# A change to a kernel

A Trainium2 kernel in raw Bass. Each change is traced through the code before it is run; then its result is given, and at the end why.

## The inputs

The reference program's inputs, by name, type and shape:

~~~text
x: float32 [1250, 1024]
src: int32 [21250]
dst: int32 [21250]
edge_type_8: int32 [21250]
edge_weight: float32 [21250]
L0_gnn_wenc: float32 [500, 1024]
L0_gnn_benc: float32 [500]
L0_gnn_wdec: float32 [1024, 500]
L0_gnn_bdec: float32 [1024]
L0_gnn_conv_weight: float32 [500, 500]
L0_gnn_lin_weight: float32 [500, 500]
L0_ffn_w1: float32 [4, 1024, 512]
L0_ffn_b1: float32 [4, 512]
L0_ffn_w2: float32 [4, 512, 1024]
L0_ffn_b2: float32 [4, 1024]
L0_ffn_wr: float32 [1024, 4]
L0_ffn_br: float32 [4]
L1_gnn_weight: float32 [8, 1024, 1024]
L1_gnn_root: float32 [1024, 1024]
L1_gnn_bias: float32 [1024]
L1_gnn_w_gate: float32 [2048, 1024]
L1_gnn_b_gate: float32 [1024]
L1_ffn_gate_w: float32 [8, 1024]
L1_ffn_gate_b: float32 [8]
L1_ffn_expert_bias: float32 [8]
L1_ffn_w1: float32 [8, 1024, 512]
L1_ffn_b1: float32 [8, 512]
L1_ffn_w2: float32 [8, 512, 1024]
L1_ffn_b2: float32 [8, 1024]
~~~

## The kernel

This version passes the check below. Parts that the changes do not touch are left out, as marked.

~~~python
from contextlib import ExitStack
import concourse.bass as bass
import numpy as np
from concourse import mybir
F32 = mybir.dt.float32
F32R = mybir.dt.float32r
BF16 = mybir.dt.bfloat16
I32 = mybir.dt.int32
U32 = mybir.dt.uint32
ALU = mybir.AluOpType
ACT = mybir.ActivationFunctionType
AX = mybir.AxisListType
P = 128
N_NODES = 1250
D = 1024
NT = -(-N_NODES // P)
NPAD = NT * P
LAST = N_NODES - (NT - 1) * P
KD = D // P
# ... lines 20 to 31 left out
SLOTS = 2 * PAIRS
# ... lines 33 to 46 left out
UNIT_END = [slots_before(j, NT) + CHANGE for j in range(3)]
assert SLOTS % RING == 0 and slots_before(3, NT) + END == SLOTS
REL = 8
# ... lines 50 to 55 stand in the diff
TSLOTS = (N_NODES + E1 * (P - 1)) // P
TTURNS = (TSLOTS - 3) // 2
TCOLS = TSLOTS + 1
# ... lines 59 to 63 left out
TOKG = [(0, 512), (512, 512), (1024, 256)]
ESLOTS = (TOP0 * N_NODES + E0 * (P - 1)) // P
# ... lines 66 to 86 left out
T_LN4 = T_U + 2 * NT
T_SLOT = T_LN4
A_ENC = 0
# ... lines 90 to 96 stand in the diff
V_PRE0 = V_ROUTE + 1
V_LIST0 = V_PRE0 + 1
V_ROOT = V_LIST0 + 1
# ... lines 100 to 107 left out
HT = NT // 2
A_REL = A_Y + 2 * NT
# ... lines 110 to 124 left out
def build(nc, a, out):
    ctx = ExitStack()
    with ctx:
        def sb(name, shape, dt=F32):
# ... lines 129 to 152 left out
        def place(name, region, shape, dt=F32, skip=0):
            return nc.alloc_sbuf_tensor_at(name, shape, dt, offset=at[region] + 4 * skip)
        X = place("X", "x", [P, NT, D])
        XT = place("XT", "xt", [P, KD, NPAD])
# ... lines 157 to 159 left out
        rows_h2 = XT[:].rearrange("p k n -> p (k n)")[:, 0:RING0 * EMBP].rearrange("p (b n) -> p b n", n=EMBP)
        XN = place("XN", "xn", [P, 2, D])
# ... lines 162 to 164 left out
        pair0 = place("pair0", "xt", [P, NT, D])
        pair1 = place("pair1", "u", [P, NT, D])
        ln2_rows = place("ln2_rows", "u", [P, NT, D])
        exp_raw = [place(f"exp_raw{i}", r, [P, 8, HALF], skip=8 * HALF) for i, r in enumerate(("xt", "u"))]
        exp_tail = [place(f"exp_tail{h}", r, [P, KH, HALF], skip=16 * HALF) for h, r in enumerate(("xt", "u"))]
        exp_w = place("exp_w", "xt", [P, 3, 20, HALF], F32R)
        exp_x = place("exp_x", "os", [P, 3, 2, KH, P], F32R)
        exp_rows = [place(f"exp_rows{b}", "xn", [P, D], skip=b * D) for b in range(2)]
        exp_h = place("exp_h", "hot", [P, HID])
        exp_hT = [place(f"exp_hT{b}", r, [P, KH, P], skip=n) for b, (r, n) in enumerate((("hot", HID), ("lists", 0)))]
# ... lines 175 to 182 stand in the diff
        c_kept = place("c_kept", "xt", [P, D], skip=16 * HALF)
        b2_rows = place("b2_rows", "xt", [E0, D], skip=16 * HALF + D)
        wh = place("wh", "w", [P, 8, HALF], F32R)
# ... lines 186 to 195 left out
        c21 = [place(f"c21_{b}", r, [P, HALF], skip=n) for b, (r, n) in enumerate((("hot", 0), ("hot", HALF), ("lists", 0)))]
# ... lines 197 to 200 left out
        score_rows = place("score_rows", "os", [8, NPAD])
# ... lines 202 to 253 left out
        iota_free = sb("iota_free", [P, SLOTS])
        iota_part = sb("iota_part", [P, 1])
        ident = sb("ident", [P, P])
        before = sb("before", [P, P])
# ... lines 258 to 272 left out
        hot = XN[:, 0, :].rearrange("p (c n) -> p c n", n=P)
# ... lines 274 to 283 left out
        bg_up = sb("bg_up", [P, 2, E0 * KH])
        w_route = sb("w_route", [P, KD, E0])
        b_route = sb("b_route", [P, E0])
        w_route2 = sb("w_route2", [P, KD, E1])
        b_route2 = sb("b_route2", [P, 2, E1])
        logits = sb("logits", [P, NT, 8])
        top = sb("top", [P, NT, 8])
        top_at = sb("top_at", [P, NT, 8], U32)
        top_f = sb("top_f", [P, NT, 8])
        gsm = sb("gsm", [P, 6, NT])
        pair_lane_oh = place("pair_lane_oh", "xn", [P, PT, P], F32R)
# ... lines 295 to 302 left out
        pair_key, pair_pos, pair_lane, pair_slot, pair_far, pair_tmp, pair_id, pair_k = (
# ... lines 304 to 309 left out
        exp_list = sb("exp_list", [P, ESLOTS], I32)
# ... lines 311 to 354 left out
        a_bank, v_bank, t_bank = banks[0:2], banks[2:4], banks[4:6]
        sum_bank = [banks[2], banks[3], banks[6], banks[7]]
        list_bank = banks[6]
        x4_bank, route_bank, scores4 = banks[6:8], banks[0], banks[1]
# ... lines 359 to 388 left out
        stats_ready, std_ready, xn_ready = sem("stats_ready"), sem("std_ready"), sem("xn_ready")
        t_full, t_read = sem("t_full"), sem("t_read")
        a_full, a_read = sem("a_full"), sem("a_read")
        v_full, v_read = sem("v_full"), sem("v_read")
# ... lines 393 to 403 left out
        gelu_b_ready, exp_piece_free, exp_wl_ready, exp_put1_done = map(sem, ("gelu_b_ready", "exp_piece_free", "exp_wl_ready", "exp_put1_done"))
        gate_exp_in, gate_exp_ready = sem("gate_exp_in"), sem("gate_exp_ready")
        (exp_w_in,) = sems(E0, "exp_w_in")
        pair_perm_ready, exp_list_ready, exp_at_ready = map(sem, ("pair_perm_ready", "exp_list_ready", "exp_at_ready"))
        exp_x_full, exp_xT_ready, exp_up_full, exp_h_ready = map(sem, ("exp_x_full", "exp_xT_ready", "exp_up_full", "exp_h_ready"))
# ... lines 409 to 441 left out
        exp_hb_ready, exp_hh_ready, exp_hl_ready, exp_wh_ready, c_keep_ready = agg_zero, consts_ready, scatter_ready, gelu_b_ready, list_ready
        stage_out = [(exp_h_out, 16 * (ESLOTS - ESLOTS // 2)), (b2_in, 16)]
        quad_in = dict(zip((11, 21, 12, 22), exp_w_in))
        part_in = x_in[0]
        a21_moved, A21 = iota_done, 5
        unit_last_in, UNIT_LAST = bias_in, 16
# ... lines 448 to 455 stand in the diff
            return quad_in[q], 48 + 16 * r
        def u2_free(i, r, n):
            return u2_out[i][0], u2_out[i][1] + 16 * (2 * (r - 1) + n)
# ... lines 459 to 472 left out
        def exp_rows_here(s):
            return rows_in[s % 2], SUM_ROWS[s % 2] + 16 * (s // 2 + 1)
# ... lines 475 to 496 left out
        def _(sp):
# ... lines 498 to 500 left out
            for i in range(2):
                lo, hi = (0, 4) if i == 0 else (4, NT - 1)
                sp.dma_start(X[:, lo:hi, :], tiles[:, lo:hi, :]).then_inc(x_in[i], 16)
            sp.wait_ge(pad_zero, 1)
            sp.dma_start(X[0:LAST, NT - 1, :], a["x"][(NT - 1) * P:N_NODES, :]).then_inc(x_in[2], 16)
# ... lines 506 to 526 left out
            sp.wait_ge(a_full, A_H2)
# ... lines 528 to 548 left out
            for m in range(NT):
                sp.wait_ge(xn_ready, NT + m + 1)
                sp.dma_start(xn_dram[m * P:(m + 1) * P, :], ln2_rows[:, m, :]).then_inc(xn_stored, 16)
# ... lines 552 to 558 stand in the diff
            sp.wait_ge(exp_wl_ready, 8)
            first_weights(3, raw[:])
            second_weights(0, tails)
# ... lines 562 to 568 left out
            for s in range(2, ESLOTS):
# ... lines 570 to 578 left out
                if s == ONE_EXPERT + 3:
                    sp.wait_ge(c_part_ready, E0)
# ... lines 581 to 596 left out
            for m in range(NT):
                sp.wait_ge(x_tile_ready, 2 * NT + m + 1)
                sp.dma_start(x3_dram[m * P:(m + 1) * P, :], X[:, m, :]).then_inc(x3_stored, 16)
# ... lines 600 to 614 left out
            for i in range(HT):
                sp.wait_ge(sl_ready, SL_READY + i + 1)
                sp.dma_start(s_dram[:, :, i, :].rearrange("j p n -> p j n"), stage[i % 2][:].bitcast(F32).rearrange("p j k n -> p j (k n)")).then_inc(stage_out[i % 2][0], 16)
                if i == 2:
                    sp.wait_ge(a_full, A_REL)
# ... lines 620 to 626 left out
            for r in range(1, REL):
# ... lines 628 to 636 left out
                sp.wait_ge(a_full, full_at(r, M7) + HT)
                lower_left_from(s_dram[2:4], part_in)
                sp.wait_ge(wl_ready, pieces_at(r, M5) + 5)
                if more:
# ... lines 641 to 643 left out
                    sp.wait_ge(a_full, full_at(r, M3) + HT)
# ... lines 645 to 647 left out
            sp.wait_ge(a_full, full_at(REL - 1, M3) + HT)
            lower_left_from(a21_dram, a21_moved)
            bottom = [a["L1_gnn_w_gate"][D:2 * D, h * HALF:(h + 1) * HALF] for h in range(2)]
            top = [a["L1_gnn_w_gate"][0:D, h * HALF:(h + 1) * HALF] for h in range(2)]
            def next_unit(j, src):
# ... lines 653 to 656 left out
                sp.wait_ge(v_full, V_ROOT + j * NT)
# ... lines 658 to 661 left out
            for j in range(2):
                sp.wait_ge(v_full, V_ROOT + 3 * NT + 2 * j + 6)
                for h in range(2):
                    rows = slice(4 * j * P, 4 * (j + 1) * P)
                    sp.dma_start(gate_raw[h][:, 4 * j:4 * j + 4, :], wide(top[h][rows, :])).then_inc(parts_in[2 * h + j], 16)
            for k in range(2):
                sp.wait_ge(gate0_out[k], 16 * NT)
            def store_x4(m):
                sp.dma_start(x3_dram[m * P:(m + 1) * P, :], X[:, m, :]).then_inc(x4_stored, 16)
# ... lines 671 to 683 left out
            def weights(new, loads, arrived):
                sp.sem_inc(sp_turn, 1)
# ... lines 686 to 688 left out
                with sp.Else():
                    sp.sem_inc(arrived, 16 * len(loads))
            def slot_words(s):
                at = slice(s, s + 1) if isinstance(s, int) else bass.ds(s, 1)
                return (sp.value_load(slot_exp[0:1, at], min_val=0, max_val=E1 - 1),
                        sp.value_load(slot_new[0:1, at], min_val=0, max_val=1))
# ... lines 695 to 712 left out
            sp.wait_ge(slot_exp_ready, 1)
            e, new = slot_words(1)
            load_w1(e, new, 1)
# ... lines 716 to 735 stand in the diff
            pool.wait_ge(pad_zero, 1)
            pool.iota(iota_free[:], [[1, SLOTS]], base=0, channel_multiplier=0,
                      allow_small_or_imprecise_dtypes=True).then_inc(iota_done, 1)
# ... lines 739 to 745 left out
            pool.memset(ident[:], 0.0).then_inc(iota_done, 1)
            pool.wait_ge(iota_done, 4)
            pool.affine_select(out=ident[:], in_=ident[:], compare_op=ALU.not_equal, fill=1.0, base=0,
# ... lines 749 to 765 left out
            def gather_expert(s):
                pool.indirect_dma_start(exp_rows[s % 2][:], None, xn_dram, bass.IndirectOffsetOnAxis(ap=exp_list[:, s:s + 1], axis=0)
                                        ).then_inc(exp_rows_in[s % 2], 16)
            def put_expert(s):
                pool.wait_ge(exp_out_ready, 2 * s + 2)
                pool.indirect_dma_start(pair_rows, bass.IndirectOffsetOnAxis(ap=exp_put[:, s:s + 1], axis=0), exp_out[s % 2][:], None,
# ... lines 772 to 779 stand in the diff
            for s in range(ESLOTS):
                put_expert(s)
            pool.wait_ge(inv_stored, 16)
            pool.wait_ge(a_full, A_Y + 1)
            inv_rows = inv_dram.rearrange("n (r o) -> (n r) o", o=1)
            with pool.Fori(0, SLOTS // RING) as i:
                pool.tensor_copy(at_ring[:, 0, :], l_inv_at[:, bass.ds(RING * i, RING)]).then_inc(at_ready, 1)
                pool.wait_ge(at_ready, i + 1)
                pool.sem_inc(issued, 1)
# ... lines 789 to 793 left out
                pool.sem_inc(issued, 1)
                pool.tensor_copy(l_inv[:, bass.ds(RING * i, RING)], inv_ring[:, :]).then_inc(inv_kept, 1)
                pool.wait_ge(inv_kept, i + 1)
                pool.sem_inc(issued, 1)
            pool.sem_inc(inv_listed, 1)
            pool.wait_ge(bias_u_in, 16)
            pool.wait_ge(x3_stored, 16 * NT)
            pool.wait_ge(a_full, full_at(REL - 1, M5) + HT)
# ... lines 802 to 829 left out
            pool.sem_inc(tok_out_free, 2)
            for s in range(TSLOTS):
# ... lines 832 to 840 left out
                if s >= 2:
                    pool.wait_ge(out_done[s % 2], 16 * (s // 2))
                    pool.sem_inc(tok_out_free, 1)
# ... lines 844 to 848 left out
        def _(pe):
            mm = nc.tensor.matmul
            pe.sem_inc(slot_summed, RING0)
# ... lines 852 to 865 left out
            mm(v_bank[0][:, 16:16 + NT], ones[:], pre[:, 1, :], start=True, stop=True).then_inc(v_full, 1)
# ... lines 867 to 883 left out
            for g, (lo, n) in enumerate(TOKG):
                pe.wait_ge(t_read, T_LN1 + 2 * min(NT, (lo + n) // P))
                for c in range(KE):
                    q = A_ENC + g * KE + c
                    if q >= 2:
                        pe.wait_ge(a_read, q - 1)
                    for k in range(KD):
                        last = mm(a_bank[q % 2][:, 0:n], w[:, k, c * P:(c + 1) * P], XT[:, k, lo:lo + n],
                                  start=(k == 0), stop=(k == KD - 1))
                        if k == KD - 1:
                            last.then_inc(a_full, 1)
# ... lines 895 to 899 left out
            pe.wait_ge(a_read, last_enc)
            w = unit(UNIT_CONVLIN)
            def from_h(base, k0, tiles=range(NT), between=lambda: None):
                for m in tiles:
                    q = base + m
                    pe.wait_ge(a_read, q - 1)
                    for k in range(KE):
                        last = mm(a_bank[q % 2][:], hT[:, k, m * P:(m + 1) * P], w[:, k0 + k, :],
                                  start=(k == 0), stop=(k == KE - 1))
                        if k == KE - 1:
                            last.then_inc(a_full, 1)
# ... lines 911 to 913 left out
            for s in range(SLOTS):
# ... lines 915 to 921 left out
                mm(sum_bank[s % 4][:, 0:EMBC], hot[:, s % RING, :], rows_h2[:, s % RING0, 0:EMBC], start=True, stop=True).then_inc(slot_summed, 1)
            def transpose_agg(m):
                transpose4(T_AGG + m, [agg[:, m, c * P:(c + 1) * P] for c in range(KE)])
            def decode(m):
                pe.wait_ge(t_read, T_AGG + m + 1)
                for h in range(2):
                    q = V_DEC + 2 * m + h
                    pe.wait_ge(v_read, q - 1)
                    o = v_bank[q % 2]
# ... lines 931 to 936 left out
                    last.then_inc(v_full, 1)
            def transpose_x2(m):
                pe.wait_ge(xn_ready, NT + m + 1)
                for j in range(2):
                    if m >= 1:
                        pe.wait_ge(exp_xT_ready, 2 * m + j - 1)
# ... lines 943 to 980 stand in the diff
            exp_regs = [pe.alloc_register(f"pe_exp{k}") for k in range(2)]
            def place_of(at, s):
                pe.reg_load([exp_regs[s % 2]], at[0:1, s:s + 1])
                return pe.snap(exp_regs[s % 2], min_val=0, max_val=2)
            def expert_rows(n):
                s, j = divmod(n, 2)
                if j == 0:
                    pe.wait_ge(*exp_rows_here(s))
                if n >= 2:
                    pe.wait_ge(exp_xl_ready, n - 1)
                for c in range(4):
                    last = nc.tensor.transpose(tx_bank[j][:, c * P:(c + 1) * P], exp_rows[s % 2][:, (4 * j + c) * P:(4 * j + c + 1) * P], ident[:])
                last.then_inc(exp_x_full, 1)
# ... lines 994 to 1044 left out
            pe.wait_ge(exp_at_ready, 1)
            expert_rows(0)
            expert_rows(1)
# ... lines 1048 to 1056 stand in the diff
                at = place_of(exp_down_at, s)
                for h in range(2):
                    expert_down(s, h, at)
                    if s == 0 and h == 0:
                        expert_hidden(ESLOTS - 1)
                if s == CONST_AT:
# ... lines 1063 to 1065 left out
                    for h in range(2):
                        cols = slice(h * HALF, (h + 1) * HALF)
                        mm(csum_bank[h], ones[:], c_kept[:, cols], start=True, stop=False)
                        mm(csum_bank[h], ones[0:E0, :], b2_rows[:, cols], start=False, stop=True).then_inc(csum_ready, 1)
# ... lines 1070 to 1074 left out
            for m in range(NT):
# ... lines 1076 to 1080 left out
                else:
                    pe.wait_ge(a_read, A_Y + m - 1)
# ... lines 1083 to 1093 left out
                last.then_inc(a_full, 1)
# ... lines 1095 to 1115 left out
            def bank_free(r, n):
                if n < 3:
                    pe.wait_ge(sums_read, summed_at(r) - HT + n + 3)
                elif n == 6:
                    pe.wait_ge(a_read, copied_at(r))
                elif 8 <= n < 8 + HT:
                    pe.wait_ge(a_read, copied_at(r) + n - 7)
                elif n >= 8 + HT:
                    pe.wait_ge(sums_read, summed_at(r) + n - 7 - HT)
            with pe.Fori(1, REL) as r:
                for p in range(7):
# ... lines 1127 to 1130 left out
                    for i in range(HT):
# ... lines 1132 to 1142 left out
                        last.then_inc(a_full, 1)
# ... lines 1144 to 1159 left out
            for j in range(4):
                for m in range(NT):
# ... lines 1162 to 1170 left out
                    for k in range(KD):
# ... lines 1172 to 1176 left out
                        if k == KD - 1:
                            last.then_inc(v_full, 1)
# ... lines 1179 to 1203 left out
            def transpose_scores(m):
# ... lines 1205 to 1207 left out
                nc.tensor.transpose(scores4[:, m * 8:m * 8 + E1], score_ring[0:E1, m % 2, :], ident[0:E1, 0:E1]).then_inc(score_full, 1)
            pe.wait_ge(consts_in, 16 * 7)
            transpose_u(0)
            for m in range(NT):
# ... lines 1212 to 1216 left out
                for h in range(2):
# ... lines 1218 to 1226 left out
                    last.then_inc(v_full, 1)
# ... lines 1228 to 1240 left out
            mm(b[:, 16:16 + E1], ones[:], pre[:, 1, 0:E1], start=True, stop=True).then_inc(v_full, 1)
# ... lines 1242 to 1246 left out
            last.then_inc(v_full, 1)
# ... lines 1248 to 1293 left out
        def _(act):
# ... lines 1295 to 1369 left out
            in_raw = [raw[:, k, :] for k in range(KD)]
# ... lines 1371 to 1702 left out
            new, next_new = new_experts(0)
# ... lines 1704 to 1707 left out
            def act_slot(i, b):
                new, next_new = new_experts(2 * i + (2 - b))
# ... lines 1710 to 1722 left out
            new = act.snap(new_regs[0], min_val=0, max_val=1)
            hidden_high(last_s, 0)
            act.wait_ge(tok_w2_in[0], 32 * (TTURNS + 2))
# ... lines 1726 to 1728 left out
        def _(dve):
            v = nc.vector
            steps = [0]
            def link(ins):
                steps[0] += 1
                ins.then_inc(dve_step, 1)
                dve.wait_ge(dve_step, steps[0])
# ... lines 1736 to 1740 left out
            def second_part(low, high, n, ready):
                dve.wait_ge(*ready)
                v.tensor_tensor(low, t_bank[n % 2][:].rearrange("p (q n) -> p q n", q=4), high.bitcast(F32),
                                ALU.subtract).then_inc(t_read, 1)
            def x_low(m):
                for j in range(2):
                    n = T_LN3 + 2 * m + j
                    part = (slice(None), m, slice(4 * j, 4 * j + 4), slice(None))
                    second_part(xl[part], xh[part], n, (xh_ready, NT + n - T_LN3 + 1))
            def tile_scale(m, base):
                dve.wait_ge(std_tile_ready, base + m + 1)
                link(v.reciprocal(rstd[:, m:m + 1], std[:, m:m + 1]))
                v.scalar_tensor_tensor(nmr[:, m:m + 1], mv[:, m, 0:1], -1.0, rstd[:, m:m + 1], ALU.mult, ALU.mult).then_inc(rstd_tile_ready, 1)
            def sort(key, groups, cols, onehot, cum, pos, bank, full, tmp, far, between=lambda: None, rows=P, least=0):
                gs = slice(0, groups)
                shape = [P, groups, cols]
# ... lines 1757 to 1770 left out
                v.tensor_tensor(pre[:, 1, gs], pre[:, 0, gs], pre[:, 2, gs], ALU.subtract).then_inc(counts_ready, 1)
                between()
                dve.wait_ge(v_full, full + 1)
# ... lines 1774 to 1781 left out
                v.sem_inc(v_read, 1)
# ... lines 1783 to 1787 left out
                else:
                    for g in range(groups):
                        part = slice(g * cols, (g + 1) * cols)
# ... lines 1791 to 1800 left out
            v.sem_inc(wl_ready, 1)
# ... lines 1802 to 1813 left out
            def first_ln():
                for m in range(NT):
                    if m in (0, 4, NT - 1):
                        dve.wait_ge(x_in[(0, 4, NT - 1).index(m)], 16)
# ... lines 1818 to 1835 left out
            v.sem_inc(scatter_ready, 1)
            dve.wait_ge(list_zero, 16)
            def permute(t, k, first=False):
# ... lines 1839 to 1843 left out
                v.tensor_scalar(perm_val[:, k, SLOTS:2 * SLOTS], perm_iota, col(e_slot), col(e_w), ALU.is_equal,
                                ALU.mult).then_inc(perm_ready, 1)
# ... lines 1846 to 1860 left out
            v.sem_inc(list_ready, 1)
            def make_hots(lo):
# ... lines 1863 to 1869 left out
                v.tensor_tensor(hot1[:, ks, :], iota(P), wide(col(l_row), P), ALU.is_equal).then_inc(hot1_ready, 1)
# ... lines 1871 to 1887 left out
            for lo in range(0, SLOTS, BATCH):
                if lo in LIN_AT:
                    m = LIN_AT.index(lo)
                    dve.wait_ge(slot_added, lo)
                    dve.wait_ge(a_full, A_LIN + m + 1)
                    v.tensor_tensor(agg[:, m, :], a_bank[(A_LIN + m) % 2][:], agg[:, m, :], ALU.add).then_inc(a_read, 1)
                    dve.wait_ge(a_read, A_LIN + m + 1)
                    if m == 0:
                        dve.wait_ge(bias_in, 16)
                    link(v.tensor_tensor(X[:, m, :], X[:, m, :], b_dec, ALU.add))
                add_slots(lo)
                if lo + RING < SLOTS:
                    make_hots(lo + RING)
                if lo in range(DEC_L_AT, DEC_L_AT + 16, BATCH):
                    for i in range((lo - DEC_L_AT) // 2, (lo - DEC_L_AT) // 2 + 2):
                        k, h = divmod(i, 2)
                        dve.wait_ge(wh_ready, 8 * SPLIT_DEC + i + 1)
                        v.tensor_tensor(dec_l[:, k, h, :], dec_raw[:, k, h, :], dec_h[:, k, h, :].bitcast(F32), ALU.subtract).then_inc(wl_ready, 1)
            dve.wait_ge(slot_added, SLOTS)
            v.sem_inc(agg_ready, 1)
            link(v.tensor_scalar(count[:], agg[:, :, EMBC:EMBP], 1.0, None, ALU.max))
# ... lines 1909 to 1922 stand in the diff
                    dve.wait_ge(v_full, q + 1)
                    v.tensor_tensor(X[:, m, cols], X[:, m, cols], v_bank[q % 2][:], ALU.add).then_inc(v_read, 1)
                dve.wait_ge(v_read, V_DEC + 2 * m + 2)
                if m == NT - 1:
# ... lines 1927 to 1934 stand in the diff
                    expert_low_count[0] += 1
                    dve.wait_ge(exp_wh_ready, 1 + expert_low_count[0])
                    v.tensor_tensor(exp_w[:, at, 8 + k, :], src[k], exp_w[:, at, k, :].bitcast(F32), ALU.subtract).then_inc(exp_wl_ready, 1)
            in_raw = [raw[:, k, :] for k in range(KD)]
            in_tails = [exp_tail[k // KH][:, k % KH, :] for k in range(KD)]
            in_place = [[exp_raw[at][:, k, :] for k in range(KD)] for at in range(2)]
            v.tensor_scalar(pair_far[:], iota_free[:, 0:PT], 0.0, NOWHERE, ALU.mult, ALU.add)
# ... lines 1942 to 1964 stand in the diff
                last = v.tensor_tensor(pair_key[:, k * NT:(k + 1) * NT], top_f[:, :, k], tok_pad[:], ALU.add)
            link(last)
            def gate_values():
# ... lines 1968 to 1970 left out
                link(v.tensor_tensor(gsm[:, 4, :], gsm[:, 3, :], gsm[:, 1, :], ALU.mult))
            sort(pair_key[:], E0, PT, pair_hot[:], pair_cum[:], pair_pos[:], v_bank[V_PRE0 % 2], V_PRE0, pair_tmp[:], pair_far[:], gate_values, least=E0)
# ... lines 1973 to 1975 left out
            v.tensor_copy(pair_lane[:], pair_t[:, 0, :])
            link(v.tensor_copy(pair_slot[:], pair_t[:, 1, :]))
            def per_pair(ap, n):
                return ap.unsqueeze(2).broadcast_to([P, PT, n])
            def numbers(n):
                return iota_free[:, 0:n].unsqueeze(1).broadcast_to([P, PT, n])
# ... lines 1982 to 1988 stand in the diff
            wrap = pair_past.rearrange("p s g -> p (s g)")
            v.tensor_scalar(wrap[:, 0:ESLOTS], pair_sum[:], 3.0, 3.0, ALU.is_ge, ALU.mult)
            link(v.tensor_scalar(wrap[:, ESLOTS:2 * ESLOTS], pair_sum[:], 2.0, 3.0, ALU.is_ge, ALU.mult))
# ... lines 1992 to 2016 stand in the diff
            def expert_x_low(n):
                dve.wait_ge(exp_xT_ready, 2 * NT + n + 1)
                v.tensor_tensor(exp_x[:, n % 3, 1, :, :], tx_bank[n % 2][:].rearrange("p (q n) -> p q n", q=4),
                                exp_x[:, n % 3, 0, :, :].bitcast(F32), ALU.subtract).then_inc(exp_xl_ready, 1)
            def add_bias(s):
# ... lines 2022 to 2024 left out
                v.tensor_tensor(exp_hT[s % 2][:], th_bank[:].rearrange("p (c n) -> p c n", c=KH),
                                exp_b1[:, s, :].unsqueeze(2).broadcast_to([P, KH, P]), ALU.add).then_inc(exp_hm_ready, 1)
            def take_bias(s):
                dve.wait_ge(*hid_here(s))
                v.tensor_tensor(exp_hr[s % 2][:], exp_hr[s % 2][:],
                                exp_gb[:, s, :].unsqueeze(2).broadcast_to([P, KH, P]), ALU.subtract).then_inc(exp_hb_ready, 1)
            def hidden_low(s):
                dve.wait_ge(exp_hh_ready, 1 + s + 1)
                v.tensor_tensor(exp_hp[s % 2][:, 1, :, :], exp_hr[s % 2][:], exp_hp[s % 2][:, 0, :, :].bitcast(F32),
                                ALU.subtract).then_inc(exp_hl_ready, 1)
            def constant_part(e, k, src):
                dve.wait_ge(exp_w_in[e], 48)
                for h in range(2):
                    gelu_b = bg_up[:, 1, KH * e + k:KH * e + k + 1]
                    if e + k == 0:
                        last = v.tensor_scalar(c_bank[h], src[h * KH + k], gelu_b, None, ALU.mult)
                    else:
                        last = v.scalar_tensor_tensor(c_bank[h], src[h * KH + k], gelu_b, c_bank[h], ALU.mult, ALU.add)
# ... lines 2043 to 2046 left out
                    dve.wait_ge(c_part_ready, e + 1)
            def add_constants(tiles):
                dve.wait_ge(csum_ready, 2)
                for m in tiles:
# ... lines 2051 to 2070 stand in the diff
                    expert_low(in_raw, 2, range(4, KD))
                if UP_PARTS1_AT <= s < UP_PARTS1_AT + KH:
                    constant_part(1, s - UP_PARTS1_AT, in_raw)
                if s in (TWICE, TWICE + 1):
                    expert_low(in_tails, 1, range(4 * (s - TWICE), 4 * (s - TWICE) + 4))
# ... lines 2076 to 2079 left out
            expert_low(in_raw, 2, range(KD))
# ... lines 2081 to 2116 left out
            def sums(i, steps):
                def part(x, m, c):
                    return x[:, m, KE * c:KE * (c + 1), :].bitcast(F32)
                lo, hi = i, HT + i
# ... lines 2121 to 2127 left out
                if 1 in steps:
# ... lines 2129 to 2133 left out
                    v.tensor_tensor(s4, s4, part(xl, lo, 1), ALU.add).then_inc(s_ready, 1)
# ... lines 2135 to 2143 left out
            def quad_l(r, p):
                src = {M1: quad11, M2: quad21, M6: quad11, M7: quad12, M4: quad21, M5: quad11, M3: quad22}[p]
                for k in range(KE):
                    dve.wait_ge(wh_ready, pieces_at(r, p) + k + 1)
                    if r == 1 and p == M1:
                        if k < KE - 1:
                            dve.wait_ge(w_free, W_FREE_REL - 7 + KE + k + 1)
                        else:
                            dve.wait_ge(a_full, A_REL)
                    v.tensor_tensor(sq_l[:, k, :], src[:, k, :], sq_h[:, k, :].bitcast(F32), ALU.subtract).then_inc(wl_ready, 1)
# ... lines 2154 to 2158 left out
            def sum_into(dst, r, p, i, other):
                dve.wait_ge(a_full, full_at(r, p) + i + 1)
# ... lines 2161 to 2172 left out
            for r in range(1, REL):
                for p in range(7):
# ... lines 2175 to 2186 left out
                    for i in range(HT):
                        if i == HT - 1:
# ... lines 2189 to 2192 left out
                            else:
                                v.sem_inc(wl_ready, 8 * SPLIT_ROOT - pieces_at(REL, M1))
                                for k in range(KD):
# ... lines 2196 to 2201 left out
                                    v.tensor_tensor(wl[:, k, :], raw[:, k, :], wh[:, k, :].bitcast(F32), ALU.subtract).then_inc(wl_ready, 1)
                        if p == M2:
# ... lines 2204 to 2208 left out
                            dve.wait_ge(a_read, copied_at(r) + i + 1)
# ... lines 2210 to 2230 left out
            def serve(s):
                dve.wait_ge(high_ready, s + 1)
                v.scalar_tensor_tensor(low_y[s % RING1][:], rows_y[s % RING1][:], l_inv[:, s:s + 1],
                                       high_y[s % 3][:].bitcast(F32), ALU.mult, ALU.subtract).then_inc(low_ready, 1)
# ... lines 2235 to 2240 left out
            def evict(q, added):
# ... lines 2242 to 2244 left out
                dve.wait_ge(v_full, V_ROOT + q + 1)
# ... lines 2246 to 2264 left out
            for j in range(4):
# ... lines 2266 to 2271 left out
                for i in range(CHANGE if j < 3 else END):
# ... lines 2273 to 2276 left out
                    if i == CHANGE - AHEAD - 1 and j < 3:
                        for k in range(KD):
                            dve.wait_ge(wh_ready, 8 * (SPLIT_ROOT + j + 1) + (k + 1))
                            v.tensor_tensor(wl[:, k, :], unit_raw[:, k, :], wh[:, k, :].bitcast(F32), ALU.subtract).then_inc(wl_ready, 1)
# ... lines 2281 to 2289 left out
            def u_low(m):
                for j in range(2):
                    part = (slice(None), m % 2, slice(4 * j, 4 * j + 4), slice(None))
# ... lines 2293 to 2366 left out
            listed = v_bank[V_LIST2 % 2][:, 0:TCOLS]
# ... lines 2368 to 2377 left out
            def rows_low(s):
                for j in range(2):
                    part = (slice(None), slice(4 * j, 4 * j + 4), slice(None))
# ... lines 2381 to 2415 left out
            new, next_new = new_experts(0)
# ... lines 2417 to 2421 left out
            def dve_slot(i, b):
                s = 2 * i + (2 - b)
                new, next_new = new_experts(s)
# ... lines 2425 to 2436 left out
            new = dve.snap(dve_news[0], min_val=0, max_val=1)
# ... lines 2438 to 2446 left out
    def padded(a, shape, fill=0):
# ... lines 2448 to 2467 left out
~~~

## The check

Each version is built for the chip and then run in the instruction-level simulator with its race detector on. The run must end, and the outputs must be finite and agree with the reference within bounds. A version can fail by a data race, a semaphore race, a deadlock, NaN or inf, wrong values, a read of memory that it has not written, or a refusal by the build. The simulator fills memory that was never written with NaN and refuses most reads of bytes that still belong to an earlier tile. The race detector takes semaphore waits and drains, with what follows from them, as order. Queue order serves between TensorE's matmuls and transposes, except in the row-tile case below; on another engine it does not order a compute instruction's write after an earlier compute instruction's read, whatever the distance. It also counts as data races, when nothing orders them, two engines on one PSUM bank and 32-partition quadrant, reads included; two matmuls from different row tiles of one tiling mode into one bank and quadrant; and two Pool instructions in which different Q7 cores both read or both write the same 16 partitions, the cores being counted from each operand's start partition. A wait on an engine's compute instruction covers its earlier compute instructions. Most reads of SBUF or PSUM bytes last written under another tensor's name are refused, padding included.

## Change 1, to the kernel above

~~~diff
--- before.py
+++ after.py
@@ -50,6 +50,7 @@
 E0 = 4
 TOP0 = 2
 PT = TOP0 * NT
+LANE_PARTS = 4
 HID = 512
 KH = HID // P
 E1 = 8
@@ -90,7 +91,7 @@
 A_H2 = A_ENC + KE * len(TOKG)
 A_LIN = A_H2 + NT
 A_ROUTE = A_LIN + NT
-A_Y = A_ROUTE + len(TOKG)
+A_Y = A_ROUTE + NT
 V_PRE = 0
 V_DEC = 1
 V_ROUTE = V_DEC + 2 * NT
@@ -175,8 +176,8 @@
         exp_b1 = place("exp_b1", "lists", [P, ESLOTS, KH], skip=HID)
         exp_gb = place("exp_gb", "lists", [P, ESLOTS, KH], skip=HID + P)
         assert ESLOTS * KH <= P and HID + P + ESLOTS * KH <= 4 * SLOTS
-        exp_mine = place("exp_mine", "hot", [P, ESLOTS, E0])
-        exp_pick = place("exp_pick", "hot", [P, ESLOTS, KH, E0], skip=128)
+        exp_mine = place("exp_mine", "sel", [P, ESLOTS, E0])
+        exp_pick = place("exp_pick", "lists", [P, ESLOTS, KH, E0])
         exp_hr = [place(f"exp_hr{b}", "xn", [P, KH, P], skip=D + b * HID) for b in range(2)]
         exp_hp = [place(f"exp_hp{b}", r, [P, 2, KH, P], F32R, skip=n) for b, (r, n) in enumerate((("xn", 0), ("os", D)))]
         exp_out = [place(f"exp_out{b}", r, [P, D]) for b, r in enumerate(("b2", "os"))]
@@ -448,8 +449,9 @@
         x4_full, xT4_ready, X4 = exp_x_full, exp_xT_ready, 2 * NT + 2 * ESLOTS
         route_full, ROUTED = exp_up_full, ESLOTS
         score_kept, SCORED = csum_read, 2 * NT
-        score_full, FULL_SCORES = stats_ready, 0
+        score_full, FULL_SCORES = stats_ready, NT - 1
         score_read, SCORES_READ = gate_exp_in, 1
+        score0_read = std_ready
         gate0_kept, b_gate_in, gate0_biased = perm_ready, list_zero, hot1_ready
         G_KEPT, G_IN, G_BIASED = PERMUTED, 16, SLOTS // BATCH
         def quad_here(q, r):
@@ -552,7 +554,7 @@
             sp.wait_ge(xn_stored, 16 * NT)
             sp.wait_ge(exp_x_full, 2 * NT)
             first_weights(1, exp_raw[1][:])
-            sp.wait_ge(a_full, A_ROUTE + len(TOKG))
+            sp.wait_ge(a_full, A_ROUTE + NT)
             first_weights(2, exp_raw[0][:])
             sp.wait_ge(*exp_rows_here(0))
             sp.wait_ge(*exp_rows_here(1))
@@ -716,20 +718,25 @@
             load_b1(e, 1)
             load_w2(e, new, 1)
             load_b2(e, 1)
-            def slot_loads(i, b):
+            def next_w1(i, b):
                 e, new = slot_words(2 * i + (2 + b))
                 sp.wait_ge(tok_w1l_ready, 16 * i + (8 * b + 9))
                 load_w1(e, new, b)
+            def slot_loads(i, b, ahead=True):
+                e, new = slot_words(2 * i + (2 + b))
                 sp.wait_ge(tok_h_ready, 2 * i + (b + 1))
                 load_b1(e, b)
+                if ahead:
+                    next_w1(i if b == 0 else i + 1, 1 - b)
                 sp.wait_ge(tok_w2l_ready, 16 * i + (8 * b + 9))
                 load_w2(e, new, b)
                 sp.wait_ge(tok_xb_ready, 2 * i + (b + 1))
                 load_b2(e, b)
+            next_w1(0, 0)
             with sp.Fori(0, TTURNS) as i:
                 slot_loads(i, 0)
                 slot_loads(i, 1)
-            slot_loads(TTURNS, 0)
+            slot_loads(TTURNS, 0, ahead=False)
         @block.gpsimd
         def _(pool):
             pool.memset(X[96:P, NT - 1, :], 0.0).then_inc(pad_zero, 1)
@@ -772,8 +779,9 @@
                                         bounds_check=TOP0 * NPAD - 1, oob_is_err=False).then_inc(put_done[s % 2], 16)
             pool.wait_ge(exp_list_ready, 1)
             pool.wait_ge(xn_stored, 16 * NT)
-            for s in range(2):
-                gather_expert(s)
+            gather_expert(0)
+            pool.wait_ge(*exp_rows_here(0))
+            gather_expert(1)
             for s in range(2, ESLOTS):
                 pool.wait_ge(exp_x_full, 2 * NT + 2 * s - 2)
                 gather_expert(s)
@@ -943,38 +951,49 @@
                     for c in range(4):
                         last = nc.tensor.transpose(banks[6 + j][:, c * P:(c + 1) * P], ln2_rows[:, m, (4 * j + c) * P:(4 * j + c + 1) * P], ident[:])
                     last.then_inc(exp_x_full, 1)
-            def route(g):
-                lo, cnt = TOKG[g]
-                pe.wait_ge(exp_xT_ready, 2 * ((lo + cnt) // P))
-                pe.wait_ge(a_read, A_ROUTE + g - 1)
+            def route(m):
+                pe.wait_ge(exp_xT_ready, 2 * m + 2)
+                pe.wait_ge(a_read, A_ROUTE + m)
                 for k in range(KD):
-                    last = mm(a_bank[(A_ROUTE + g) % 2][0:E0, 0:cnt], w_route[:, k, :], XT[:, k, lo:lo + cnt],
-                              start=(k == 0), stop=(k == KD - 1))
+                    last = mm(route_bank[0:E0, 0:P], w_route[:, k, :], XT[:, k, m * P:(m + 1) * P], start=(k == 0), stop=(k == KD - 1))
                 last.then_inc(a_full, 1)
+            def transpose_scores0(m):
+                pe.wait_ge(a_read, A_ROUTE + m + 1)
+                if m >= 1:
+                    pe.wait_ge(score0_read, m)
+                turned = nc.tensor.transpose(scores4[:, m * 8:m * 8 + E0], score_rows[0:E0, m * P:(m + 1) * P], ident[0:E0, 0:E0])
+                if m < NT - 1:
+                    turned.then_inc(score_full, 1)
+                else:
+                    turned.then_inc(v_full, 1)
             pe.wait_ge(agg_ready, 1)
             transpose_agg(0)
-            for m in range(NT + 2):
+            for m in range(NT + 1):
                 if m + 1 < NT:
                     transpose_agg(m + 1)
                 if m < NT:
                     decode(m)
                 if m >= 2:
                     transpose_x2(m - 2)
-                if m in (6, NT, NT + 1):
-                    route((6, NT, NT + 1).index(m))
-            q = V_ROUTE
-            pe.wait_ge(a_read, A_ROUTE + len(TOKG))
-            for m in range(NT):
-                last = nc.tensor.transpose(v_bank[q % 2][:, m * 8:m * 8 + E0], score_rows[0:E0, m * P:(m + 1) * P], ident[0:E0, 0:E0])
-            last.then_inc(v_full, 1)
+                if m >= 3:
+                    route(m - 3)
+                if m >= 4:
+                    transpose_scores0(m - 4)
+            route(NT - 2)
+            transpose_x2(NT - 1)
+            transpose_scores0(NT - 3)
+            transpose_scores0(NT - 2)
+            route(NT - 1)
+            transpose_scores0(NT - 1)
             pe.wait_ge(counts_ready, 2)
             pe.wait_ge(v_read, V_PRE0 - 1)
             b = v_bank[V_PRE0 % 2]
             mm(b[:, 0:E0], before[:], pre[:, 1, 0:E0], start=True, stop=True)
             mm(b[:, 16:16 + E0], ones[:], pre[:, 1, 0:E0], start=True, stop=True).then_inc(v_full, 1)
-            pe.wait_ge(pair_perm_ready, 1)
             pe.wait_ge(v_read, V_LIST0 - 1)
             for t in range(PT):
+                if t % (PT // LANE_PARTS) == 0:
+                    pe.wait_ge(pair_perm_ready, t // (PT // LANE_PARTS) + 1)
                 last = mm(v_bank[V_LIST0 % 2][:, 0:2 * ESLOTS], pair_lane_oh[:, t, :], pair_val[:, t, :, :].rearrange("p j s -> p (j s)"),
                           start=(t == 0), stop=(t == PT - 1))
             last.then_inc(v_full, 1)
@@ -1048,9 +1067,11 @@
             for s in range(ESLOTS):
                 at = place_of(exp_up_at, s)
                 for j in range(2):
-                    if s + 1 < ESLOTS:
+                    if 1 <= s < ESLOTS - 1:
                         expert_rows(2 * s + 2 + j)
                     expert_up(s, j, at)
+                    if s == 0:
+                        expert_rows(2 + j)
                     if j == 0 and s >= 1:
                         expert_hidden(s - 1)
             for s in range(ESLOTS):
@@ -1909,14 +1930,26 @@
             v.reciprocal(count[:], count[:]).then_inc(inv_ready, 1)
             def agg_low(m):
                 second_part(agg_l[:, m % 2, :, :], agg_h[:, m % 2, :, :], T_AGG + m, (xh_ready, m + 1))
-            def keep_route(g):
-                lo, cnt = TOKG[g]
-                dve.wait_ge(a_full, A_ROUTE + g + 1)
-                v.tensor_copy(score_rows[0:E0, lo:lo + cnt], a_bank[(A_ROUTE + g) % 2][0:E0, 0:cnt]).then_inc(a_read, 1)
+            def keep_route(m):
+                dve.wait_ge(a_full, A_ROUTE + m + 1)
+                v.tensor_copy(score_rows[0:E0, m * P:(m + 1) * P], route_bank[0:E0, 0:P]).then_inc(a_read, 1)
+            def choose0(m):
+                if m < NT - 1:
+                    dve.wait_ge(score_full, m + 1)
+                else:
+                    dve.wait_ge(v_full, V_ROUTE + 1)
+                v.tensor_tensor(logits[:, m, 0:E0], scores4[:, m * 8:m * 8 + E0], b_route[:], ALU.add).then_inc(score0_read, 1)
+                dve.wait_ge(score0_read, m + 1)
+                link(v.max(top[:, m, :], logits[:, m, :]))
+                return v.max_index(top_at[:, m, :], top[:, m, :], logits[:, m, :])
             agg_low(0)
             for m in range(NT):
                 if m + 1 < NT:
                     agg_low(m + 1)
+                if m >= 4:
+                    keep_route(m - 4)
+                if m >= 5:
+                    choose0(m - 5)
                 for h in range(2):
                     q = V_DEC + 2 * m + h
                     cols = slice(h * HALF, (h + 1) * HALF)
@@ -1927,8 +1960,6 @@
                     link(v.tensor_scalar(X[:, m, :], X[:, m, :], pad_mask[:], None, ALU.mult))
                 ln_stats(m).then_inc(x_tile_ready, 1)
                 tile_scale(m, NT)
-                if m == NT - 2:
-                    keep_route(0)
             expert_low_count = [0]
             def expert_low(src, at, pieces):
                 for k in pieces:
@@ -1942,23 +1973,15 @@
             for k in range(TOP0):
                 v.tensor_copy(pair_id[:, k * NT:(k + 1) * NT], tok_id[:])
                 v.tensor_scalar(pair_k[:, k * NT:(k + 1) * NT], tok_id[:], 0.0, float(k), ALU.mult, ALU.add)
-            expert_low(in_raw, 2, range(0, 3))
-            keep_route(1)
-            expert_low(in_raw, 2, range(3, KD))
-            keep_route(2)
-            q = V_ROUTE
-            dve.wait_ge(v_full, q + 1)
-            scores = v_bank[q % 2][:, 0:NT * 8].rearrange("p (m e) -> p m e", e=8)
-            for m in range(NT):
-                last = v.tensor_tensor(logits[:, m, 0:E0], scores[:, m, 0:E0], b_route[:], ALU.add)
+            for m in range(NT - 4, NT - 1):
+                keep_route(m)
+                choose0(m - 1)
+            expert_low(in_raw, 2, range(0, 4))
+            choose0(NT - 2)
+            keep_route(NT - 1)
+            last = choose0(NT - 1)
             link(last)
             v.sem_inc(v_read, 1)
-            for m in range(NT):
-                last = v.max(top[:, m, :], logits[:, m, :])
-            link(last)
-            for m in range(NT):
-                last = v.max_index(top_at[:, m, :], top[:, m, :], logits[:, m, :])
-            link(last)
             link(v.tensor_copy(top_f[:], top_at[:]))
             v.tensor_tensor(gsm[:, 0, :], top[:, :, 1], top[:, :, 0], ALU.subtract).then_inc(gate_exp_in, 1)
             for k in range(TOP0):
@@ -1982,7 +2005,11 @@
             link(v.tensor_tensor(pair_in_slot, numbers(ESLOTS), per_pair(pair_slot[:], ESLOTS), ALU.is_equal))
             v.tensor_tensor(pair_val[:, :, 0, :], pair_in_slot, per_pair(pair_id[:], ESLOTS), ALU.mult)
             v.tensor_tensor(pair_val[:, :, 1, :], pair_in_slot, per_pair(pair_k[:], ESLOTS), ALU.mult)
-            v.tensor_tensor(pair_lane_oh[:], numbers(P), per_pair(pair_lane[:], P), ALU.is_equal).then_inc(pair_perm_ready, 1)
+            for part in range(LANE_PARTS):
+                ts = slice(part * PT // LANE_PARTS, (part + 1) * PT // LANE_PARTS)
+                shape = [P, PT // LANE_PARTS, P]
+                v.tensor_tensor(pair_lane_oh[:, ts, :], iota_free[:, 0:P].unsqueeze(1).broadcast_to(shape),
+                                pair_lane[:, ts].unsqueeze(2).broadcast_to(shape), ALU.is_equal).then_inc(pair_perm_ready, 1)
             link(v.tensor_tensor(pair_past, iota_free[:, 0:ESLOTS].unsqueeze(2).broadcast_to([P, ESLOTS, E0 - 1]),
                                  pre[:, 5, 0:E0 - 1].unsqueeze(1).broadcast_to([P, ESLOTS, E0 - 1]), ALU.is_ge))
             link(v.tensor_reduce(pair_sum[:], pair_past, AX.X, ALU.add))
@@ -1992,25 +2019,18 @@
             v.scalar_tensor_tensor(exp_up_at[:], wrap[:, 0:ESLOTS], 2.0, pair_sum[:], ALU.add, ALU.subtract)
             link(v.scalar_tensor_tensor(exp_down_at[:], pair_sum[:], 1.0, wrap[:, ESLOTS:2 * ESLOTS], ALU.add, ALU.subtract))
             v.sem_inc(exp_at_ready, 1)
-            dve.wait_ge(gelu_b_ready, 1)
             link(v.tensor_tensor(exp_mine[:], pair_sum[:].unsqueeze(2).broadcast_to([P, ESLOTS, E0]),
                                  iota_free[:, 0:E0].unsqueeze(1).broadcast_to([P, ESLOTS, E0]), ALU.is_equal))
-            for j, mine in enumerate((exp_b1, exp_gb)):
-                for c in range(KH):
-                    of_c = bg_up[:, j, :].rearrange("p (e c) -> p c e", e=E0)[:, c, :].unsqueeze(1).broadcast_to([P, ESLOTS, E0])
-                    last = v.tensor_tensor(exp_pick[:, :, c, :], exp_mine[:], of_c, ALU.mult)
-                link(last)
-                link(v.tensor_reduce(mine[:].rearrange("p s c -> p (s c)"), exp_pick[:].rearrange("p s c e -> p (s c) e"), AX.X, ALU.add))
-            expert_low(in_place[1], 1, range(0, 1))
+            expert_low(in_raw, 2, range(4, 6))
             dve.wait_ge(v_full, V_LIST0 + 1)
             listed = v_bank[V_LIST0 % 2][:, 0:ESLOTS]
-            v.tensor_scalar(exp_list[:], listed, 1.0, 0.0, ALU.subtract, ALU.max)
+            link(v.tensor_scalar(exp_list[:], listed, 1.0, 0.0, ALU.subtract, ALU.max))
+            v.sem_inc(exp_list_ready, 1)
             link(v.tensor_scalar(pair_sum[:], listed, 0.0, float(1 << 14), ALU.is_equal, ALU.mult))
             link(v.scalar_tensor_tensor(pair_sum[:], v_bank[V_LIST0 % 2][:, ESLOTS:2 * ESLOTS], 1.0, pair_sum[:], ALU.mult, ALU.add))
             link(v.scalar_tensor_tensor(pair_sum[:], listed, float(TOP0), pair_sum[:], ALU.mult, ALU.add))
             link(v.tensor_scalar(exp_put[:], pair_sum[:], float(TOP0), None, ALU.subtract))
             v.sem_inc(v_read, 1)
-            v.sem_inc(exp_list_ready, 1)
             def piece_l(unit, k):
                 dve.wait_ge(wh_ready, 8 * unit + (k + 1))
                 v.tensor_tensor(wl[:, k, :], raw[:, k, :], wh[:, k, :].bitcast(F32), ALU.subtract).then_inc(wl_ready, 1)
@@ -2051,20 +2071,34 @@
                     for h in range(2):
                         cols = slice(h * HALF, (h + 1) * HALF)
                         v.tensor_tensor(X[:, m, cols], X[:, m, cols], csum_bank[h], ALU.add).then_inc(csum_read, 1)
-            expert_low(in_place[1], 1, range(1, KD))
-            expert_low(in_place[0], 0, range(0, 2))
+            def slot_biases():
+                dve.wait_ge(gelu_b_ready, 1)
+                for j, mine in enumerate((exp_b1, exp_gb)):
+                    for c in range(KH):
+                        of_c = bg_up[:, j, :].rearrange("p (e c) -> p c e", e=E0)[:, c, :].unsqueeze(1).broadcast_to([P, ESLOTS, E0])
+                        last = v.tensor_tensor(exp_pick[:, :, c, :], exp_mine[:], of_c, ALU.mult)
+                    link(last)
+                    link(v.tensor_reduce(mine[:].rearrange("p s c -> p (s c)"), exp_pick[:].rearrange("p s c e -> p (s c) e"), AX.X, ALU.add))
+            expert_low(in_raw, 2, range(6, KD))
+            expert_low(in_place[1], 1, range(0, 4))
             expert_x_low(0)
             expert_x_low(1)
-            expert_low(in_place[0], 0, range(2, KD))
+            expert_low(in_place[1], 1, range(4, KD))
             for s in range(ESLOTS):
                 if s + 1 < ESLOTS:
                     expert_x_low(2 * s + 2)
+                if s == 0:
+                    slot_biases()
+                if s == 1:
+                    expert_low(in_place[0], 0, range(0, 4))
                 if s == ONE_EXPERT - 1:
                     expert_low(in_raw, 2, range(0, 4))
                 if s >= 1:
                     add_bias(s - 1)
                 if s + 1 < ESLOTS:
                     expert_x_low(2 * s + 3)
+                if s == 1:
+                    expert_low(in_place[0], 0, range(4, KD))
                 if UP_PARTS_AT <= s < UP_PARTS_AT + KH:
                     constant_part(0, s - UP_PARTS_AT, in_tails)
                 if s == ONE_EXPERT - 1:
~~~

### Trace

**Step 1. Hunks in order.**
- `LANE_PARTS = 4` is new.
- `A_Y` is based on `NT` routes, no longer 3.
- `exp_mine` moves to region "sel", and `exp_pick` to "lists" offset 0.
- `FULL_SCORES` becomes 9, and `score0_read = std_ready` is new.
- SP waits for `A_ROUTE + NT`. Its token loads hoist W1 through `next_w1`.
- Pool waits for gather 0 before issuing gather 1.
- PE routes per tile into bank 0 and transposes scores into bank 1. The list matmuls wait in four parts. `expert_rows(2)` and `(3)` follow `expert_up(0, j)`.
- DVE gets `keep_route(m)` and `choose0(m)`, a four-part `pair_lane_oh`, an earlier `exp_list_ready`, later `slot_biases`, and rescheduled `expert_low` calls.

**Step 2. Constants.** NT=10, PT=20, ESLOTS=3008//128=23. With KE=4, `A_H2`=12, `A_LIN`=22, `A_ROUTE`=32, and `A_Y` goes from 35 to 42. `V_ROUTE`=21, `V_PRE0`=22, `V_LIST0`=23. Ten routes give ten `a_full` and ten `a_read` increments, ending at 42. The count agrees. The parity of `A_Y` flips, but the printed encoder, H2 and LIN users index by `q % 2`. The deciding lines for the first two Y tiles are left out.

**Step 3. Is the per-tile route protected in bank 0?** `route(0)` waits `a_read` 32, already met because all ten LIN tiles were read before `agg_ready`. It increments `a_full` to 33. `keep_route(0)` waits 33, reads `route_bank`, and raises `a_read` to 33. `route(1)` waits 33. At m=9, `route(9)` waits 41, given by `keep_route(8)`. PE write and DVE read alternate in bank 0. `exp_xT_ready >= 2m+2` covers the XT columns of tile m.

**Step 4. Bank 1 and the scores.** `transpose_scores0(0)` waits `a_read` 33. The last LIN occupant, q=31, was read before `agg_ready`. For m=1, `score0_read >= 1` is the read of tile 0. For m=9 it needs 9, from `choose0(8)`. The PE write never meets the DVE read. Transposes 0 to 8 raise `score_full` to 9, which is the new `FULL_SCORES`; the ninth index raises `v_full` to 22, matching `V_ROUTE + 1`. `std_ready` has no other printed user.

**Step 5. Can the interleaving lock?** PE trip m does decode(m), x2(m-2), route(m-3), scores(m-4). DVE trip m does `agg_low(m+1)`, `keep_route(m-4)`, `choose0(m-5)`, then the decode reads.
- m=4: PE `scores(0)` needs keep(0), at the head of DVE trip 4. DVE's earlier `agg_low(5)` needs `transpose_agg(5)`, at the head of PE trip 4. Keep(0) needs route(0), PE trip 3.
- m=7: PE route(4) needs keep(3), DVE trip 7, which needs route(3), PE trip 6. PE scores(3) needs keep(3) and choose(2), both DVE trip 7; choose(2) needs scores(2), PE trip 6.
- Tail: DVE ends trip 9 with keep(5), choose(4). Then it runs keep 6, choose 5, keep 7, choose 6, keep 8, choose 7, four weight pieces, choose 8, keep 9, choose 9. PE runs x2(8), route 7, scores 6, route 8, x2(9), scores 7, scores 8, route 9, scores 9. Route 8 needs keep 7, which follows choose 5, which needs scores 5 from trip 9. Scores 8 needs choose 7, which needs scores 7. Route 9 needs keep 8. No cycle.

**Step 6. Is the DVE chain ordered?** In `choose0` the add increments `score0_read`, and DVE waits m+1 before `v.max`. The max is linked before `max_index`. The final `link(last)` covers the earlier ones, so `top_f` reads complete data. The Trainium skill's VectorE page warns that same-engine read-after-write needs a wait; these are present. Columns 4 to 7 of `logits` are read by the max. No filler is printed between the DVE aggregate and the old max, so it lies in an earlier left-out place.

**Step 7. Reuse after routing.** The `V_PRE0` matmul goes to `v_bank[0]`, waiting `v_read` 21, all decodes. The list goes to `v_bank[1]` with `v_read` 22, which DVE gives after `choose0(9)`. So both score banks are also read before later PE work. `exp_x` overlays `score_rows` in "os", but ACT writes it only after expert transposes, behind the PE score reads.

**Step 8. Lane parts.** Slices are 0:5, 5:10, 10:15 and 15:20. PE waits 1, 2, 3, 4 at t=0, 5, 10, 15. `pair_val` was written before the first part, whose increment covers it. One `start` at t=0 serves the whole group. Whether `pair_perm_ready` is reused under another name is not printed.

**Step 9. Moved arrays.** `exp_pick` takes 368 words at "lists" 0, and `exp_b1` starts at 512. `exp_hT[1]` takes 0:512, first written by `add_bias(1)` in trip 2. `slot_biases` finishes with linked reductions in trip 0. Leaving "hot" matters, since `exp_h` and `exp_hT[0]` lie there and live during trip 0. `exp_mine` takes 92 words in "sel"; the other occupants of "sel" are in left-out lines. Its sole use, after a link, is in `slot_biases`, which precedes `add_bias(0)` in trip 1.

**Step 10. Does the early `exp_list_ready` release `exp_put` too soon?** Pool's gathers read only `exp_list`, which is linked. `put_expert(0)` waits `exp_out_ready` 2. That output needs the hidden rows, hence `add_bias(0)`, issued by DVE after the linked `exp_put` write. Closed by that chain. `pair_sum` is overwritten only after the linked `exp_mine`.

**Step 11. Weights and experts.** DVE order stays set 2, set 1, set 0, so `1 + expert_low_count` still matches. SP's wait on `exp_wl_ready` 8 is met after pieces 6 and 7, behind nothing SP owes. Set 0 now comes in trip 1. Placements are expert 0 to 2, 1 to 1, 2 to 0 by `2 + wrap - sum`. With each expert holding at least one slot, slots 0 and 1 can name only sets 2 and 1; slot 2 is the first to name set 0. If `expert_up` demanded 24 at slot 0 it would lock, because `expert_x_low(2)` now needs rows after `expert_up(0, 0)`. Those waits are left out, so no finding rests on them.
`expert_rows(2)` and `(3)` occur once, at s=0; s=1..21 supply 4 to 45. Gather 1 waits only for gather 0's completion, which needs no PE work.

**Step 12. Token loads.** TSLOTS=17, TTURNS=7. `next_w1(0,0)` loads slot 2. Turn 0 loads slot 3 after `tok_w1l_ready` 17, then slot 4 after 25. Turn 6, b=1, loads slot 16 after 16*7+9=121. The last call does not load ahead. Each slot is loaded once with its former W1 wait. Waiting 17 before `load_w2` of slot 2 asks for W1 of slot 1, already loaded, with both first W2 sets present. This gives no visible cycle.

**Step 13. Weighing.** No printed line yields a fault. The leading doubt is a lock through the unseen weight waits in `expert_up`, then the unseen "sel" occupants. The riskiest printed access is the shared score bank, closed by `pe.wait_ge(score0_read, m)`. The forecast is a pass.

Verdict before the run: it passes the check (chance of passing: 71 in 100).

### Result

The version passed the check. It also gave the right result on a Trainium2 chip.

## Why change 1 passed

A near version failed with a data race:

~~~text
PsumBankConflict: PSUM bank conflict (core 0): PE WRITE(pair0) and the earlier DVE READ(pair0) both use PSUM bank 0, partitions 0-31, and nothing orders them: the earlier instruction is DVE instruction #673 and engine PE is only synchronized with DVE instructions through #666.
Prior Instruction I-24625 : DVE TensorCopy wait:S[a_full]>=33 out=[dt.float32@score_rows_108_set:[[1280, 4], [1, 128]]] in=[dt.float32@pair0_set:[[1024, 4], [1, 128]]]  update:S[a_read]++1
[cut]
~~~

From that version to this one:

~~~diff
--- before.py
+++ after.py
@@ -177,6 +177,6 @@
         exp_gb = place("exp_gb", "lists", [P, ESLOTS, KH], skip=HID + P)
         assert ESLOTS * KH <= P and HID + P + ESLOTS * KH <= 4 * SLOTS
-        exp_mine = place("exp_mine", "hot", [P, ESLOTS, E0])
-        exp_pick = place("exp_pick", "hot", [P, ESLOTS, KH, E0], skip=128)
+        exp_mine = place("exp_mine", "sel", [P, ESLOTS, E0])
+        exp_pick = place("exp_pick", "lists", [P, ESLOTS, KH, E0])
         exp_hr = [place(f"exp_hr{b}", "xn", [P, KH, P], skip=D + b * HID) for b in range(2)]
         exp_hp = [place(f"exp_hp{b}", r, [P, 2, KH, P], F32R, skip=n) for b, (r, n) in enumerate((("xn", 0), ("os", D)))]
@@ -954,8 +954,7 @@
             def route(m):
                 pe.wait_ge(exp_xT_ready, 2 * m + 2)
-                if m >= 1:
-                    pe.wait_ge(a_read, A_ROUTE + m - 1)
+                pe.wait_ge(a_read, A_ROUTE + m)
                 for k in range(KD):
-                    last = mm(route_bank[0:E0, (m % 2) * P:(m % 2 + 1) * P], w_route[:, k, :], XT[:, k, m * P:(m + 1) * P], start=(k == 0), stop=(k == KD - 1))
+                    last = mm(route_bank[0:E0, 0:P], w_route[:, k, :], XT[:, k, m * P:(m + 1) * P], start=(k == 0), stop=(k == KD - 1))
                 last.then_inc(a_full, 1)
             def transpose_scores0(m):
@@ -1934,5 +1933,5 @@
             def keep_route(m):
                 dve.wait_ge(a_full, A_ROUTE + m + 1)
-                v.tensor_copy(score_rows[0:E0, m * P:(m + 1) * P], route_bank[0:E0, (m % 2) * P:(m % 2 + 1) * P]).then_inc(a_read, 1)
+                v.tensor_copy(score_rows[0:E0, m * P:(m + 1) * P], route_bank[0:E0, 0:P]).then_inc(a_read, 1)
             def choose0(m):
                 if m < NT - 1:
~~~

The likeliest place to break was PSUM bank 0, shared by PE's `route(m)` writes and DVE's `keep_route(m-1)` reads. This version uses `pe.wait_ge(a_read, A_ROUTE + m)`. With `A_ROUTE` = 32, `route(1)` waits for 33, the value given by the copy of tile 0.

The near version waited for `A_ROUTE + m - 1`, only 32 at m=1, and relied on alternating column halves, `(m % 2) * P`. Its message names the DVE copy with `wait:S[a_full]>=33`, which is `keep_route(0)`. The PE write is likely `route(1)`, since the message does not print that instruction. PE was synchronized with DVE only through #666, while the copy is #673.

The deciding rule is in the message and the Trainium skill's PSUM page: two engines on one bank and 32-partition quadrant conflict, disjoint columns included. `[0:E0]` lies in partitions 0-31 of bank 0 in both halves, so the halves gave no protection. The page calls this a hardware error with wrong data, so the near version could be harmed on a chip (not run).

Bank 1 has the same need. `pe.wait_ge(score0_read, m)` holds each score transpose until DVE has read the previous tile's scores.

The trace in hindsight. The forecast was right. Step 3 decided it: `route(1)` needs `a_read` 33, from `keep_route(0)`. Step 13 ranked bank 1 as riskiest, while the near version broke in bank 0; step 4 covers bank 1 soundly.

Step 9 says "`exp_h` and `exp_hT[0]` lie there and live during trip 0", which is false for `exp_hT[0]`: `add_bias(0)` writes it in trip 1, at words 512 and up, and the old `exp_pick` covered only words 128 to 495. The point about `exp_h` is not refuted: it takes words 0 to 511 of "hot", which both old places overlap, though the lines that write it are left out.

Step 7 on ACT's writes, step 11 on each expert's least slot, and step 12 on the base of `tok_w1l_ready` rested on left-out lines. The pass settles, for the tested run, the doubts about `expert_up`'s weight waits, "sel", the first Y tiles and reuse of `pair_perm_ready`.

To carry over. When per-tile PE results are packed into one PSUM bank and 32-partition quadrant that another engine empties tile by tile, check that each write waits for the previous tile's read. Alternating columns within the bank does not replace that wait.
